# A change to a kernel

A Trainium2 kernel in raw Bass. Each change is traced through the code before it is run; then its result is given, and at the end why.

## The reference

~~~python
import numpy as np
import jax
import jax.numpy as jnp
def _softmax(x, axis=-1):
    return jax.nn.softmax(x, axis=axis)
def _gelu(x):
    return jax.nn.gelu(x, approximate=True)
def _silu(x):
    return jax.nn.silu(x)
def _sigmoid(x):
    return jax.nn.sigmoid(x)
def _layernorm(x, axis=-1, eps=1e-05):
    m = jnp.mean(x, axis=axis, keepdims=True)
    v = jnp.var(x, axis=axis, keepdims=True)
    return (x - m) / jnp.sqrt(v + eps)
def _scatter_add(tgt, idx, src, axis=0):
    return tgt.at[idx].add(src)
def _segment_sum(src, seg, n):
    return jax.ops.segment_sum(src, seg, n)
kernel_name = 'mk_adj_preln_d1_adj_r2_455312'
def setup_inputs(seed: int=0):
    np.random.seed(seed)
    _w = jnp.asarray
    def _rec_inputs():
        import jax
        import jax.numpy as jnp
        _gk = jax.random.key(seed)
        x = -0.0005207 + 1.001 * jax.random.normal(jax.random.fold_in(_gk, 1), (8192, 128), jnp.float32)
        _a = jax.random.bernoulli(jax.random.fold_in(_gk, 2), 0.000976562, (8192, 8192))
        _a = jnp.logical_or(_a, jnp.eye(8192, dtype=bool))
        _af = _a.astype(jnp.float32)
        _af = _af * jax.random.uniform(jax.random.fold_in(_gk, 3), (8192, 8192), jnp.float32, 0.05, 1)
        adj = _af
        return (x, adj)
    x, adj = _rec_inputs()
    def _L0_gnn_setup():
        import jax, jax.numpy as jnp
        import numpy as np
        ALPHA = 0.1
        N, F = (8192, 128)
        key = jax.random.key(seed)
        k1, k2, k3 = jax.random.split(key, 3)
        x = jax.random.normal(k1, (N, F), dtype=jnp.float32)
        adj = jax.random.uniform(k2, (N, N), dtype=jnp.float32)
        h = jax.random.normal(k3, (N, F), dtype=jnp.float32)
        return {'x': x, 'adj': adj, 'h': h}
    _L0_gnn_all = _L0_gnn_setup()
    _L0_gnn_in = {k: v for k, v in _L0_gnn_all.items() if k in ('h',)}
    del _L0_gnn_all
    return {'x': x, 'adj': adj, 'L0_gnn_h': _L0_gnn_in['h']}
def reference(x, adj, L0_gnn_h):
    import jax
    import jax.numpy as jnp
    def _L0_gnn_ref(x, adj, h):
        import jax, jax.numpy as jnp
        import numpy as np
        ALPHA = 0.1
        N, F = (8192, 128)
        return (1.0 - ALPHA) * (adj @ x) + ALPHA * h
    h = jnp.maximum(_layernorm(x, axis=-1), 0.0)
    x = x + _L0_gnn_ref(h, adj, L0_gnn_h)
    return x
_drawn_inputs = setup_inputs
def setup_inputs(seed=0):
    import zlib
    import numpy as np
    out = dict(_drawn_inputs(seed))
    spreads = {}
    factors = {}
    for name, (base, spread) in spreads.items():
        noise = np.random.default_rng([zlib.crc32(name.encode()), seed]).standard_normal(out[name].shape)
        drawn = base * np.exp(spread * noise) if base else spread * noise
        out[name] = jnp.asarray(drawn.astype(out[name].dtype))
    for name, factor in factors.items():
        out[name] = (out[name] * factor).astype(out[name].dtype)
    return out
~~~

## The kernel

This version passes the check below. Lines that stand in the diff are not repeated here, as marked.

~~~python
import concourse.bass as bass
from concourse import mybir
from contextlib import ExitStack
def gnn_layer_kernel(nc: bass.Bass, x: bass.AP, adj: bass.AP, L0_gnn_h: bass.AP, out: bass.AP):
    fp32 = mybir.dt.float32
    fp32r = mybir.dt.float32r
    ALU = mybir.AluOpType
    ACT = mybir.ActivationFunctionType
    ALPHA, EPS = 0.1, 1e-5
# ... lines 10 to 89 stand in the diff
    ctx = ExitStack()
# ... lines 91 to 140 stand in the diff
        res_summed = sem("res_summed")
# ... lines 142 to 462 stand in the diff
    import numpy as _np
    import concourse.bacc as _bacc
    from concourse import mybir as _mybir
    from concourse.bass_utils import run_bass_kernel_spmd as _run
    nc = _bacc.Bacc("TRN2", target_bir_lowering=False, num_devices=1)
    arrays, args = {}, []
    for name in _INS:
        a = _np.ascontiguousarray(inputs[name])
        arrays[f"in_{name}_dram"] = a
        args.append(nc.dram_tensor(f"in_{name}_dram", a.shape, _mybir.dt.from_np(a.dtype), kind="ExternalInput").ap())
    for i, (shape, dtype) in enumerate(_OUTS):
        dt = _mybir.dt.from_np(_np.dtype(dtype))
        args.append(nc.dram_tensor(f"out_{i}_dram", shape, dt, kind="ExternalOutput").ap())
    gnn_layer_kernel(nc, *args)
    r = _run(nc, [arrays], core_ids=[0])
    got = tuple(r.results[0][f"out_{i}_dram"] for i in range(len(_OUTS)))
    return got[0]
~~~

## The check

Each version is built for the chip and then run in the instruction-level simulator with its race detector on. The run must end, and the outputs must be finite and agree with the reference within bounds. A version can fail by a data race, a semaphore race, a deadlock, NaN or inf, wrong values, a read of memory that it has not written, or a refusal by the build. The simulator fills memory that was never written with NaN and refuses most reads of bytes that still belong to an earlier tile.

## Change 1, to the kernel above

~~~diff
--- before.py
+++ after.py
@@ -10,80 +10,49 @@
     P, QUAD = 128, 32
     N, F = x.shape
     NQ = P // QUAD
-    KQ = N // NQ
     CHUNK = 512
     CHUNKS = N // CHUNK
     BLOCKS = CHUNK // QUAD
-    W = 256
-    WINDOWS = KQ // W
-    TILES = W // QUAD
-    PAIRS = TILES // 2
+    W = 512
+    WINDOWS = N // NQ // W
+    PAIRS = W // QUAD // 2
     CPAIRS = WINDOWS * PAIRS
-    ADJ_RING = 4
-    AHEAD = ADJ_RING - 1
-    X_RING = 4
-    RING = 4
-    RAW_RING = 4
-    PLAIN_RING = 4
+    S = CHUNK // P
+    LOADED = 16 * NQ
+    ADJ_RING = 3
+    PLAIN_RING = 2
+    RAW_RING = 5
+    HIGH_RING = 4
+    TURN_RING = 2
+    LOW_LAG = 3
+    VECTOR_LAG = 2
     PIECES = 2
     PW = W // PIECES
-    S = CHUNK // P
-    LOADED = 16 * NQ
-    COPY_AT = 2
-    WRITE_AT = 5
-    STORE_AT = 6
-    FIRST_COPY_AT = 0
-    FIRST_WRITE_AT = 2
-    FIRST_STORE_AT = 3
-    def is_split(w, g):
-        return g >= 2 if w == 0 else g % 2 == 0 or (g == 1 and w in (2, 3, 5, 6))
-    def on_vector(w, g):
-        return g == 1 and w in (2, 5)
-    class Turn:
-        def __init__(self, chunks, windows):
-            self.chunks, self.windows = chunks, windows
-            pairs = [(v, g) for v in range(WINDOWS) for g in range(PAIRS)]
-            self.split = [(v, g) for v, g in pairs if is_split(windows[v], g)]
-            self.plain = [(v, g) for v, g in pairs if not is_split(windows[v], g)]
-            self.on_vector = [(v, g) for v, g in pairs if on_vector(windows[v], g)]
-            self.on_gpsimd = [(v, g) for v, g in self.split if (v, g) not in self.on_vector]
-    HALF = WINDOWS // 2
-    OPENING = [Turn([v % 2 for v in range(WINDOWS)], [b * HALF + v // 2 for v in range(WINDOWS)])
-               for b in range(2)]
-    REGULAR = Turn(None, list(range(WINDOWS)))
-    SPLITS, PLAINS = len(REGULAR.split), len(REGULAR.plain)
-    VECTORS, GPSIMDS = len(REGULAR.on_vector), len(REGULAR.on_gpsimd)
-    assert SPLITS % RING == 0 and SPLITS % RAW_RING == 0 and PLAINS % PLAIN_RING == 0
-    for turn in OPENING:
-        assert len(turn.split) == SPLITS and len(turn.on_vector) == VECTORS
-    assert not is_split(0, 0) and not is_split(WINDOWS - 1, PAIRS - 1)
-    assert not any(on_vector(w, PAIRS - 1) for w in range(WINDOWS))
-    def turn_of(b):
-        if isinstance(b, int) and b < 3:
-            return (OPENING + [REGULAR])[b], (OPENING[:1] + OPENING)[b]
-        return REGULAR, REGULAR
-    def place(b, v):
-        turn, _ = turn_of(b)
-        return (turn.chunks[v] if turn.chunks else b), turn.windows[v]
-    H_SPLIT, H_PLAIN = REGULAR.split, REGULAR.plain
-    MOMENTS_BEFORE = (2, 0)
-    ROOT_AT = (1, 0)
-    SCALES_AFTER = (3, 1)
-    def next_layernorm(b, v):
-        if isinstance(b, int) and b < 2 and v % 2 == 0 and turn_of(b)[0].windows[v] + 1 < WINDOWS:
-            return turn_of(b)[0].windows[v] + 1
-        return None
-    def pair(b, v, g):
-        return b * CPAIRS + v * PAIRS + g
-    def held_slot_before(split, b, v, g):
-        turn, before = turn_of(b)
-        pairs, earlier = (turn.split, before.split) if split else (turn.plain, before.plain)
-        i = pairs.index((v, g)) - (RING if split else PLAIN_RING)
-        if i >= 0:
-            return pair(b, *pairs[i])
-        return None if isinstance(b, int) and b == 0 else pair(b - 1, *earlier[i])
+    KINDS = ("PGGDGPGG" "PGGDGPGG" "PGGDGPPG" "PGGDGPGG")
+    SPLIT_K = [k for k in range(CPAIRS) if KINDS[k] != "P"]
+    PLAIN_K = [k for k in range(CPAIRS) if KINDS[k] == "P"]
+    assert KINDS[-1] == "G" and len(KINDS) == CPAIRS
+    ORDER = [(u, w * PAIRS + g) for w in range(WINDOWS) for u in range(2) for g in range(PAIRS)]
+    ORDER += [(u, k) for u in range(2, CHUNKS) for k in range(CPAIRS)]
+    PLACES = len(ORDER)
+    KIND = [KINDS[k] for _, k in ORDER]
+    SPLITS = [s for s in range(PLACES) if KIND[s] != "P"]
+    PLAINS = [s for s in range(PLACES) if KIND[s] == "P"]
+    POOLS = [s for s in range(PLACES) if KIND[s] == "G"]
+    VECTORS = [s for s in range(PLACES) if KIND[s] == "D"]
+    NTH_SPLIT = {s: i for i, s in enumerate(SPLITS)}
+    NTH_PLAIN = {s: i for i, s in enumerate(PLAINS)}
+    NTH_POOL = {s: i for i, s in enumerate(POOLS)}
+    NTH_VECTOR = {s: i for i, s in enumerate(VECTORS)}
+    END = {u: max(s for s in range(PLACES) if ORDER[s][0] == u) for u in range(CHUNKS)}
+    GROUPS = 8
+    TILES = 8
+    GP = TILES // 2
+    BEGIN = [None, 0, 6, 10, 20, 25, 36, 41]
+    ROOT_AFTER, RECIP_AFTER, SCALE_AFTER, H_AFTER, H_LOW_AFTER = 1, 2, 3, 6, 8
+    COPY_AFTER, BACK_AFTER, WRITE_AFTER, STORE_AFTER = 7, 10, 14, 18
     adj_v = adj.rearrange("(u j r) (q w c) -> u q w r j c", j=BLOCKS, r=QUAD, q=NQ, w=WINDOWS)
-    x_k = x.rearrange("(q w t c) f -> q w c t f", q=NQ, w=WINDOWS, c=QUAD)
+    x_k = x.rearrange("(q l t c) f -> q l c t f", q=NQ, l=GROUPS, c=QUAD)
     x_m = x.rearrange("(u p s) f -> u p s f", p=P, s=S)
     h_m = L0_gnn_h.rearrange("(u p s) f -> u p s f", p=P, s=S)
     out_m = out.rearrange("(u p s) f -> u p s f", p=P, s=S)
@@ -91,50 +60,56 @@
     with ctx:
         def sb(name, shape, dt=fp32):
             return ctx.enter_context(nc.sbuf_tensor(name, shape, dt))
+        def ps(name, shape):
+            return ctx.enter_context(nc.psum_tensor(name, shape, fp32))
         def sem(name):
             return ctx.enter_context(nc.semaphore(name))
         adj_sb = sb("adj_sb", [P, ADJ_RING, BLOCKS, W])
         plain_t = sb("plain_t", [P, PLAIN_RING, 2, CHUNK])
+        raw_at = -(-nc.sbuf_base // 32) * 32
         raw_t = sb("raw_t", [P, RAW_RING, 2, CHUNK])
-        a_hi = sb("a_hi", [P, RING, 2, CHUNK], fp32r)
-        a_lo = sb("a_lo", [P, RING, 2, CHUNK], fp32r)
-        x_sb = sb("x_sb", [P, X_RING, TILES, F])
-        h_plain = sb("h_plain", [P, PLAINS, 2, F])
-        h_hi = sb("h_hi", [P, SPLITS, 2, F], fp32r)
-        h_lo = sb("h_lo", [P, SPLITS, 2, F], fp32r)
-        acc_sb = sb("acc_sb", [P, CHUNK])
-        x_res = sb("x_res", [P, S, F])
-        h_res = sb("h_res", [P, S, F])
-        out_sb = sb("out_sb", [P, S, F])
+        a_lo = nc.alloc_sbuf_tensor_at("a_lo", [P, RAW_RING, 2, CHUNK], fp32r, offset=raw_at)
+        a_hi = sb("a_hi", [P, HIGH_RING, 2, CHUNK], fp32r)
+        h_plain = sb("h_plain", [P, len(PLAIN_K), 2, F])
+        h_hi = sb("h_hi", [P, len(SPLIT_K), 2, F], fp32r)
+        h_lo = sb("h_lo", [P, len(SPLIT_K), 2, F], fp32r)
+        scratch = sb("scratch", [P, 4, CHUNK])
         ident = sb("ident", [P, P])
+        eps = sb("eps", [P, 1])
         stats = sb("stats", [P, TILES, 6])
-        moments = sb("moments", [P, WINDOWS, TILES, 2])
-        var_eps = sb("var_eps", [P, WINDOWS, TILES])
-        root = sb("root", [P, WINDOWS, TILES])
-        recip = sb("recip", [P, TILES])
+        moments = sb("moments", [P, 2, TILES, 2])
+        root = sb("root", [P, 2, TILES])
+        recip = sb("recip", [P, 2, TILES])
+        var_eps = sb("var_eps", [P, TILES])
+        minus_mean = sb("minus_mean", [P, TILES])
         newton = sb("newton", [P, TILES])
-        rstd = sb("rstd", [P, WINDOWS, TILES])
-        shift = sb("shift", [P, WINDOWS, TILES])
-        acc = ctx.enter_context(nc.psum_tensor("acc", [P, 2, CHUNK], fp32))
-        back = ctx.enter_context(nc.psum_tensor("back", [P, S, F], fp32))
+        rstd = sb("rstd", [P, 2, TILES])
+        shift = sb("shift", [P, 2, TILES])
+        acc = ps("acc", [P, 2, CHUNK])
+        turned = ps("turned", [P, TURN_RING, 2, CHUNK])
+        back = ps("back", [P, 2, CHUNK])
+        x_sb = scratch[:, :, :].rearrange("p (l a) (t f) -> p l (a t) f", l=2, f=F)
+        acc_sb, x_res, h_res, out_sb = (scratch[:, i, :] for i in range(4))
         first_piece_loaded = [sem(f"first_piece_loaded{b}") for b in range(PIECES)]
-        last_piece_loaded = [sem(f"last_piece_loaded{b}") for b in range(PIECES)]
         window_loaded = [sem(f"window_loaded{w}") for w in range(ADJ_RING)]
-        x_loaded = [sem(f"x_loaded{w}") for w in range(WINDOWS)]
-        ident_zeroed = sem("ident_zeroed")
+        x_loaded = [sem(f"x_loaded{w}") for w in range(GROUPS)]
+        const_ready = sem("const_ready")
         ident_ready = sem("ident_ready")
-        stat_step = sem("stat_step")
-        var_ready = sem("var_ready")
+        stats_ready = sem("stats_ready")
+        moments_ready = sem("moments_ready")
         root_ready = sem("root_ready")
+        recip_ready = sem("recip_ready")
+        scale_step = sem("scale_step")
         scales_ready = sem("scales_ready")
         h_ready = sem("h_ready")
         h_hi_ready = sem("h_hi_ready")
         h_lo_ready = sem("h_lo_ready")
-        pair_transposed = sem("pair_transposed")
+        pair_turned = sem("pair_turned")
         a_hi_ready = sem("a_hi_ready")
-        a_lo_gpsimd = sem("a_lo_gpsimd")
-        a_lo_vector = sem("a_lo_vector")
-        pair_used = sem("pair_used")
+        low_by_pool = sem("low_by_pool")
+        low_by_vector = sem("low_by_vector")
+        pair_fed = sem("pair_fed")
+        low_used = sem("low_used")
         acc_copied = sem("acc_copied")
         turned_back = sem("turned_back")
         res_loaded = sem("res_loaded")
@@ -142,321 +117,301 @@
         out_ready = sem("out_ready")
         out_stored = sem("out_stored")
         block = ctx.enter_context(nc.Block())
-        def load_window(eng, quadrants, b, v):
-            u, w = place(b, v)
+        def load_window(eng, quadrants, v):
+            u, k = ORDER[v * PAIRS]
             for q in quadrants:
                 eng.dma_start(adj_sb[q * QUAD:(q + 1) * QUAD, v % ADJ_RING, :, :],
-                              adj_v[u, q, w]).then_inc(window_loaded[v % ADJ_RING], 16)
-        def load_in_pieces(eng, quadrants, b, v, loaded):
-            u, w = place(b, v)
-            for k in range(PIECES):
+                              adj_v[u, q, k // PAIRS]).then_inc(window_loaded[v % ADJ_RING], 16)
+        def load_first_window(eng, quadrants):
+            for b in range(PIECES):
                 for q in quadrants:
-                    eng.dma_start(adj_sb[q * QUAD:(q + 1) * QUAD, v % ADJ_RING, :, k * PW:(k + 1) * PW],
-                                  adj_v[u, q, w, :, :, k * PW:(k + 1) * PW]).then_inc(loaded[k], 16)
-        def wait_for_low_part(eng, b, v, g):
-            turn, _ = turn_of(b)
-            if (v, g) in turn.on_vector:
-                eng.wait_ge(a_lo_vector, b * VECTORS + turn.on_vector.index((v, g)) + 1)
+                    eng.dma_start(adj_sb[q * QUAD:(q + 1) * QUAD, 0, :, b * PW:(b + 1) * PW],
+                                  adj_v[0, q, 0, :, :, b * PW:(b + 1) * PW]).then_inc(first_piece_loaded[b], 16)
+        def wait_window_free(eng, v):
+            eng.wait_ge(pair_turned, (v - ADJ_RING + 1) * PAIRS)
+        def wait_low(eng, s):
+            if KIND[s] == "D":
+                eng.wait_ge(low_by_vector, NTH_VECTOR[s] + 1)
             else:
-                eng.wait_ge(a_lo_gpsimd, b * GPSIMDS + turn.on_gpsimd.index((v, g)) + 1)
+                eng.wait_ge(low_by_pool, NTH_POOL[s] + 1)
+        def pairs_of_group(lg):
+            return range(lg * GP, (lg + 1) * GP)
+        def h_tiles_made(lg):
+            return (lg + 1) * TILES
+        @block.sync
+        def _(sp):
+            def load_x_group(lg):
+                if lg >= 2:
+                    sp.wait_ge(h_ready, h_tiles_made(lg - 2))
+                for q in (0, 2, 1, 3):
+                    sp.dma_start(x_sb[q * QUAD:(q + 1) * QUAD, lg % 2, :, :], x_k[q, lg]).then_inc(x_loaded[lg], 16)
+            load_x_group(0)
+            load_first_window(sp, (0, 1))
+            load_x_group(1)
+            x_after_window = {2: (2,), 3: (3,), 4: (4, 5), 6: (6, 7)}
+            for v in range(1, PLACES // PAIRS):
+                if v >= ADJ_RING:
+                    wait_window_free(sp, v)
+                load_window(sp, (0, 1), v)
+                for lg in x_after_window.get(v, ()):
+                    load_x_group(lg)
         @block.gpsimd
         def _(pool):
-            nc.gpsimd.memset(ident[:, :], 0.0).then_inc(ident_zeroed, 1)
-            pool.wait_ge(ident_zeroed, 1)
+            steps = [0]
+            def step(ins):
+                steps[0] += 1
+                ins.then_inc(scale_step, 1)
+                pool.wait_ge(scale_step, steps[0])
+            def layernorm_scales(lg):
+                i = lg % 2
+                pool.wait_ge(moments_ready, lg + 1)
+                nc.gpsimd.tensor_scalar(var_eps[:, :], moments[:, i, :, 1], EPS, 1.0, ALU.add, ALU.mult)
+                step(nc.gpsimd.tensor_scalar(minus_mean[:, :], moments[:, i, :, 0], -1.0, 0.0, ALU.mult, ALU.add))
+                pool.wait_ge(recip_ready, lg + 1)
+                step(nc.gpsimd.tensor_tensor(newton[:, :], recip[:, i, :], recip[:, i, :], ALU.mult))
+                step(nc.gpsimd.tensor_tensor(newton[:, :], newton[:, :], var_eps[:, :], ALU.mult))
+                step(nc.gpsimd.tensor_scalar(newton[:, :], newton[:, :], -0.5, 1.5, ALU.mult, ALU.add))
+                step(nc.gpsimd.tensor_tensor(rstd[:, i, :], recip[:, i, :], newton[:, :], ALU.mult))
+                nc.gpsimd.tensor_tensor(shift[:, i, :], minus_mean[:, :], rstd[:, i, :],
+                                        ALU.mult).then_inc(scales_ready, 1)
+            def low_part(s):
+                i = NTH_SPLIT[s]
+                pool.wait_ge(a_hi_ready, i + 1)
+                nc.gpsimd.tensor_tensor(a_lo[:, i % RAW_RING, :, :], raw_t[:, i % RAW_RING, :, :],
+                                        a_hi[:, i % HIGH_RING, :, :].bitcast(fp32),
+                                        ALU.subtract).then_inc(low_by_pool, 1)
+            nc.gpsimd.memset(eps[:, :], EPS).then_inc(const_ready, 1)
+            nc.gpsimd.memset(ident[:, :], 0.0).then_inc(const_ready, 1)
+            pool.wait_ge(const_ready, 2)
             nc.gpsimd.affine_select(out=ident[:, :], in_=ident[:, :], compare_op=ALU.not_equal, fill=1.0,
                                     base=0, pattern=[[-1, P]], channel_multiplier=1).then_inc(ident_ready, 1)
-            def low_part(b, v, g):
-                i = turn_of(b)[0].split.index((v, g))
-                pool.wait_ge(a_hi_ready, b * SPLITS + i + 1)
-                nc.gpsimd.tensor_tensor(a_lo[:, i % RING, :, :], raw_t[:, i % RAW_RING, :, :],
-                                        a_hi[:, i % RING, :, :].bitcast(fp32), ALU.subtract).then_inc(a_lo_gpsimd, 1)
-            def low_part_of_h(k):
-                w, g = H_SPLIT[k]
-                pool.wait_ge(h_hi_ready, k + 1)
-                nc.gpsimd.tensor_tensor(h_lo[:, k, :, :], x_sb[:, w % X_RING, 2 * g:2 * g + 2, :],
-                                        h_hi[:, k, :, :].bitcast(fp32), ALU.subtract).then_inc(h_lo_ready, 1)
-            for b in range(2):
-                for v, g in OPENING[b].split:
-                    if v % 2 == 0:
-                        low_part_of_h(H_SPLIT.index((OPENING[b].windows[v], g)))
-                    if (v, g) in OPENING[b].on_gpsimd:
-                        low_part(b, v, g)
-            with pool.Fori(2, CHUNKS) as b:
-                for v, g in REGULAR.on_gpsimd:
-                    low_part(b, v, g)
-        @block.sync
-        def _(sp):
-            def load_x_window(w):
-                for q in (0, 2, 1, 3):
-                    sp.dma_start(x_sb[q * QUAD:(q + 1) * QUAD, w % X_RING, :, :], x_k[q, w]).then_inc(x_loaded[w], 16)
-            load_x_window(0)
-            load_in_pieces(sp, (0, 1), 0, 0, first_piece_loaded)
-            for b in range(2):
-                for v in range(WINDOWS):
-                    w = next_layernorm(b, v)
-                    if w is not None:
-                        if w >= X_RING:
-                            sp.wait_ge(h_ready, (w - X_RING + 1) * TILES)
-                            sp.wait_ge(h_lo_ready, sum(of <= w - X_RING for of, _ in H_SPLIT))
-                        load_x_window(w)
-                    if b or v:
-                        if b or v >= ADJ_RING:
-                            sp.wait_ge(pair_transposed, pair(b, v - ADJ_RING + 1, 0))
-                        load_window(sp, (0, 1), b, v)
-            with sp.Fori(2, CHUNKS - 1) as b:
-                for v in range(WINDOWS):
-                    sp.wait_ge(pair_transposed, pair(b, v - ADJ_RING + 1, 0))
-                    load_window(sp, (0, 1), b, v)
-            for v in range(WINDOWS):
-                sp.wait_ge(pair_transposed, pair(CHUNKS - 1, v - ADJ_RING + 1, 0))
-                if v < WINDOWS - 1:
-                    load_window(sp, (0, 1), CHUNKS - 1, v)
-                else:
-                    load_in_pieces(sp, (0, 1), CHUNKS - 1, v, last_piece_loaded)
+            layernorm_scales(0)
+            for s in range(PLACES):
+                for lg in range(1, GROUPS):
+                    if s == BEGIN[lg] + SCALE_AFTER:
+                        layernorm_scales(lg)
+                if KIND[s] == "G":
+                    low_part(s)
         @block.scalar
         def _(act):
-            load_in_pieces(act, (2, 3), 0, 0, first_piece_loaded)
-            load_window(act, (2, 3), 0, 1)
-            def load_ahead(b, v, last):
-                if isinstance(b, int) and b == 0 and v == 0:
-                    for ahead in range(2, AHEAD + 1):
-                        load_window(act, (2, 3), 0, ahead)
-                elif v + AHEAD < WINDOWS:
-                    act.wait_ge(pair_transposed, pair(b, v, 0))
-                    if last and v + AHEAD == WINDOWS - 1:
-                        load_in_pieces(act, (2, 3), b, v + AHEAD, last_piece_loaded)
-                    else:
-                        load_window(act, (2, 3), b, v + AHEAD)
-                elif not last:
-                    act.wait_ge(pair_transposed, pair(b, v, 0))
-                    load_window(act, (2, 3), b + 1, v + AHEAD - WINDOWS)
-            def take_root(w):
-                act.wait_ge(var_ready, w + 1)
-                nc.scalar.activation(root[:, w, :], var_eps[:, w, :], ACT.Sqrt).then_inc(root_ready, 1)
-            def make_h(w, g):
-                act.wait_ge(scales_ready, w + 1)
+            def take_root(lg):
+                act.wait_ge(moments_ready, lg + 1)
+                nc.scalar.activation(root[:, lg % 2, :], moments[:, lg % 2, :, 1], ACT.Sqrt,
+                                     bias=eps[:, :]).then_inc(root_ready, 1)
+            def make_h(k):
+                lg, j = k // GP, k % GP
+                act.wait_ge(scales_ready, lg + 1)
+                if KINDS[k] == "P":
+                    to = h_plain[:, PLAIN_K.index(k), :, :]
+                else:
+                    n = SPLIT_K.index(k)
+                    bank = n % 2
+                    to = back[:, bank, 0:2 * F].rearrange("p (t f) -> p t f", f=F)
+                    if n >= 2:
+                        act.wait_ge(h_lo_ready, n - 1)
                 for i in range(2):
-                    t = 2 * g + i
-                    x_tile = x_sb[:, w % X_RING, t, :]
-                    to = x_tile if is_split(w, g) else h_plain[:, H_PLAIN.index((w, g)), i, :]
-                    nc.scalar.activation(to, x_tile, ACT.Relu, bias=shift[:, w, t:t + 1],
-                                         scale=rstd[:, w, t:t + 1]).then_inc(h_ready, 1)
-                if is_split(w, g):
-                    act.wait_ge(h_ready, w * TILES + 2 * g + 2)
-                    nc.scalar.copy(h_hi[:, H_SPLIT.index((w, g)), :, :],
-                                   x_sb[:, w % X_RING, 2 * g:2 * g + 2, :]).then_inc(h_hi_ready, 1)
-            def high_part(b, v, g):
-                i = turn_of(b)[0].split.index((v, g))
-                act.wait_ge(pair_transposed, pair(b, v, g) + 1)
-                held = held_slot_before(True, b, v, g)
-                if held is not None:
-                    act.wait_ge(pair_used, held + 1)
-                nc.scalar.copy(a_hi[:, i % RING, :, :], raw_t[:, i % RAW_RING, :, :]).then_inc(a_hi_ready, 1)
-            def load_residual(u, very_first):
-                if not very_first:
+                    t = 2 * j + i
+                    last = nc.scalar.activation(to[:, i, :], x_sb[:, lg % 2, t, :], ACT.Relu,
+                                                bias=shift[:, lg % 2, t:t + 1], scale=rstd[:, lg % 2, t:t + 1])
+                    last.then_inc(h_ready, 1)
+                if KINDS[k] != "P":
+                    act.wait_ge(h_ready, 2 * k + 2)
+                    nc.scalar.copy(h_hi[:, n, :, :], to).then_inc(h_hi_ready, 1)
+            def high_part(s):
+                i = NTH_SPLIT[s]
+                act.wait_ge(pair_turned, s + 1)
+                if i >= HIGH_RING:
+                    before = SPLITS[i - HIGH_RING]
+                    act.wait_ge(pair_fed, before + 1)
+                    wait_low(act, before)
+                if KIND[s] == "D":
+                    raw = turned[:, NTH_VECTOR[s] % TURN_RING, :, :]
+                else:
+                    raw = raw_t[:, i % RAW_RING, :, :]
+                nc.scalar.copy(a_hi[:, i % HIGH_RING, :, :], raw).then_inc(a_hi_ready, 1)
+            def load_residual(u):
+                if u == 0:
+                    act.wait_ge(h_ready, h_tiles_made(GROUPS - 1))
+                else:
                     act.wait_ge(out_ready, u)
-                    act.wait_ge(out_stored, 16 * u)
-                act.dma_start(x_res[:, :, :], x_m[u]).then_inc(res_loaded, 16)
-                act.dma_start(h_res[:, :, :], h_m[u]).then_inc(res_loaded, 16)
-            def copy_acc(u, parity, very_first):
-                act.wait_ge(pair_used, pair(1, WINDOWS - 1, 0) if very_first else pair(u + 1, 0, 0))
-                if not very_first:
+                act.dma_start(x_res.rearrange("p (s f) -> p s f", f=F), x_m[u]).then_inc(res_loaded, 16)
+                act.dma_start(h_res.rearrange("p (s f) -> p s f", f=F), h_m[u]).then_inc(res_loaded, 16)
+            def copy_acc(u):
+                act.wait_ge(low_used, NTH_SPLIT[END[u]] + 1)
+                if u > 0:
                     act.wait_ge(turned_back, u)
-                nc.scalar.copy(acc_sb[:, :], acc[:, parity, :]).then_inc(acc_copied, 1)
+                nc.scalar.copy(acc_sb, acc[:, u % 2, :]).then_inc(acc_copied, 1)
             def store(u):
                 act.wait_ge(out_ready, u + 1)
-                act.dma_start(out_m[u], out_sb[:, :, :]).then_inc(out_stored, 16)
-            def split_turn(b, parity, last=False):
-                opening = isinstance(b, int) and b < 2
-                for v in range(WINDOWS):
-                    load_ahead(b, v, last)
-                    if isinstance(b, int) and b == 1 and v == 0:
-                        load_residual(0, True)
-                    elif not opening and v == 0 and not (isinstance(b, int) and b == 2):
-                        load_residual(b - 1, False)
-                    for g in range(PAIRS):
-                        if opening and v % 2 == 0:
-                            make_h(place(b, v)[1], g)
-                        if is_split(place(b, v)[1], g):
-                            high_part(b, v, g)
-                        if next_layernorm(b, v) is not None and g == ROOT_AT[b > 0 or v > 0]:
-                            take_root(next_layernorm(b, v))
-                    if isinstance(b, int) and b == 2 and v == FIRST_COPY_AT:
-                        copy_acc(0, 0, True)
-                    if not opening and v == COPY_AT:
-                        copy_acc(b - 1, 1 - parity, False)
-                    if isinstance(b, int) and b == 2 and v == FIRST_STORE_AT:
-                        store(0)
-                        load_residual(1, False)
-                    elif not opening and v == STORE_AT:
-                        store(b - 1)
-                        if last:
-                            load_residual(b, False)
+                act.dma_start(out_m[u], out_sb.rearrange("p (s f) -> p s f", f=F)).then_inc(out_stored, 16)
+            load_first_window(act, (2, 3))
+            for v in range(1, ADJ_RING):
+                load_window(act, (2, 3), v)
             take_root(0)
-            for b in range(4):
-                split_turn(b, b % 2)
-            with act.Fori(2, CHUNKS // 2 - 1) as two:
-                split_turn(2 * two, 0)
-                split_turn(2 * two + 1, 1)
-            split_turn(CHUNKS - 2, 0)
-            split_turn(CHUNKS - 1, 1, last=True)
-            copy_acc(CHUNKS - 1, 1, False)
-            store(CHUNKS - 1)
+            for s in range(PLACES + STORE_AFTER):
+                if s % PAIRS == 0 and ADJ_RING <= s // PAIRS + ADJ_RING - 1 < PLACES // PAIRS:
+                    wait_window_free(act, s // PAIRS + ADJ_RING - 1)
+                    load_window(act, (2, 3), s // PAIRS + ADJ_RING - 1)
+                for lg in range(1, GROUPS):
+                    if s == BEGIN[lg] + ROOT_AFTER:
+                        take_root(lg)
+                for k in pairs_of_group(0):
+                    if s == k:
+                        make_h(k)
+                for lg in range(1, GROUPS):
+                    for k in pairs_of_group(lg):
+                        if s == (k if lg == 1 else BEGIN[lg] + H_AFTER + k % GP):
+                            make_h(k)
+                if s in NTH_SPLIT:
+                    high_part(s)
+                for u in range(CHUNKS):
+                    if s == END[u] + COPY_AFTER:
+                        if u == 0:
+                            load_residual(0)
+                        copy_acc(u)
+                    if s == END[u] + STORE_AFTER:
+                        store(u)
+                        if u + 1 < CHUNKS:
+                            load_residual(u + 1)
             act.wait_ge(out_stored, 16 * CHUNKS)
         @block.vector
         def _(dve):
-            steps = [0]
-            def step(ins):
-                steps[0] += 1
-                ins.then_inc(stat_step, 1)
-                dve.wait_ge(stat_step, steps[0])
-            def layernorm_moments(w):
-                dve.wait_ge(x_loaded[w], LOADED)
+            def layernorm_moments(lg):
+                dve.wait_ge(x_loaded[lg], LOADED)
                 for t in range(TILES):
-                    last = nc.vector.bn_stats(stats[:, t, :], x_sb[:, w % X_RING, t, :])
-                step(last)
+                    last = nc.vector.bn_stats(stats[:, t, :], x_sb[:, lg % 2, t, :])
+                last.then_inc(stats_ready, 1)
+                dve.wait_ge(stats_ready, lg + 1)
+                if lg >= 2:
+                    dve.wait_ge(scales_ready, lg - 1)
                 for t in range(TILES):
-                    last = nc.vector.bn_aggr(moments[:, w, t, :], stats[:, t, :])
-                step(last)
-                nc.vector.tensor_scalar(var_eps[:, w, :], moments[:, w, :, 1], EPS, None,
-                                        ALU.add).then_inc(var_ready, 1)
-            def layernorm_scales(w):
-                dve.wait_ge(root_ready, w + 1)
-                step(nc.vector.reciprocal(recip[:, :], root[:, w, :]))
-                step(nc.vector.tensor_tensor(newton[:, :], var_eps[:, w, :], recip[:, :], ALU.mult))
-                step(nc.vector.tensor_tensor(newton[:, :], newton[:, :], root[:, w, :], ALU.add))
-                step(nc.vector.tensor_scalar(newton[:, :], newton[:, :], 0.5, None, ALU.mult))
-                step(nc.vector.reciprocal(rstd[:, w, :], newton[:, :]))
-                nc.vector.scalar_tensor_tensor(out=shift[:, w, :], in0=moments[:, w, :, 0], scalar=-1.0,
-                                               in1=rstd[:, w, :], op0=ALU.mult,
-                                               op1=ALU.mult).then_inc(scales_ready, 1)
-            def transpose_pair(b, v, g):
-                turn, before = turn_of(b)
-                if (v, g) in turn.split:
-                    i = turn.split.index((v, g))
+                    last = nc.vector.bn_aggr(moments[:, lg % 2, t, :], stats[:, t, :])
+                last.then_inc(moments_ready, 1)
+            def layernorm_recip(lg):
+                dve.wait_ge(root_ready, lg + 1)
+                nc.vector.reciprocal(recip[:, lg % 2, :], root[:, lg % 2, :]).then_inc(recip_ready, 1)
+            def low_part_of_h(k):
+                n = SPLIT_K.index(k)
+                dve.wait_ge(h_hi_ready, n + 1)
+                made = back[:, n % 2, 0:2 * F].rearrange("p (t f) -> p t f", f=F)
+                nc.vector.tensor_tensor(h_lo[:, n, :, :], made, h_hi[:, n, :, :].bitcast(fp32),
+                                        ALU.subtract).then_inc(h_lo_ready, 1)
+            def turn_pair(s):
+                g = s % PAIRS
+                slot = s // PAIRS % ADJ_RING
+                if s < PAIRS:
+                    if g % (PAIRS // PIECES) == 0:
+                        dve.wait_ge(first_piece_loaded[g // (PAIRS // PIECES)], LOADED)
+                elif g == 0:
+                    loads = s // PAIRS // ADJ_RING + (slot > 0)
+                    dve.wait_ge(window_loaded[slot], loads * LOADED)
+                blocks = adj_sb[:, slot, :, 2 * g * QUAD:2 * (g + 1) * QUAD]
+                if KIND[s] == "P":
+                    i = NTH_PLAIN[s]
+                    to = plain_t[:, i % PLAIN_RING, :, :]
+                    if i >= PLAIN_RING:
+                        dve.wait_ge(pair_fed, PLAINS[i - PLAIN_RING] + 1)
+                elif KIND[s] == "G":
+                    i = NTH_SPLIT[s]
                     to = raw_t[:, i % RAW_RING, :, :]
                     if i >= RAW_RING:
-                        wait_for_low_part(dve, b, *turn.split[i - RAW_RING])
-                    elif not (isinstance(b, int) and b == 0):
-                        wait_for_low_part(dve, b - 1, *before.split[i - RAW_RING])
-                else:
-                    i = turn.plain.index((v, g))
-                    to = plain_t[:, i % PLAIN_RING, :, :]
-                    held = held_slot_before(False, b, v, g)
-                    if held is not None:
-                        dve.wait_ge(pair_used, held + 1)
-                blocks = adj_sb[:, v % ADJ_RING, :, 2 * g * QUAD:2 * (g + 1) * QUAD]
+                        dve.wait_ge(low_used, i - RAW_RING + 1)
+                else:
+                    to = turned[:, NTH_VECTOR[s] % TURN_RING, :, :]
                 nc.vector.transpose(to.rearrange("p t (j r) -> p t j r", r=QUAD),
-                                    blocks.rearrange("p j (t c) -> p t j c", c=QUAD)).then_inc(pair_transposed, 1)
-            def low_part(b, v, g):
-                i = turn_of(b)[0].split.index((v, g))
-                dve.wait_ge(a_hi_ready, b * SPLITS + i + 1)
-                nc.vector.tensor_tensor(a_lo[:, i % RING, :, :], raw_t[:, i % RAW_RING, :, :],
-                                        a_hi[:, i % RING, :, :].bitcast(fp32), ALU.subtract).then_inc(a_lo_vector, 1)
-            def transpose_window(b, v, pieces=None):
-                turn, _ = turn_of(b)
-                if pieces is None:
-                    loads = b * (WINDOWS // ADJ_RING) + v // ADJ_RING + (v % ADJ_RING > 0)
-                    dve.wait_ge(window_loaded[v % ADJ_RING], loads * LOADED)
-                for g in range(PAIRS):
-                    if pieces is not None and g % (PAIRS // PIECES) == 0:
-                        dve.wait_ge(pieces[g // (PAIRS // PIECES)], LOADED)
-                    w = next_layernorm(b, v)
-                    if w is not None and g == MOMENTS_BEFORE[b > 0 or v > 0]:
-                        layernorm_moments(w)
-                    transpose_pair(b, v, g)
-                    if g > 0 and (v, g - 1) in turn.on_vector:
-                        low_part(b, v, g - 1)
-                    if w is not None and g == SCALES_AFTER[b > 0 or v > 0]:
-                        layernorm_scales(w)
+                                    blocks.rearrange("p j (t c) -> p t j c", c=QUAD)).then_inc(pair_turned, 1)
+            def low_part(s):
+                i = NTH_SPLIT[s]
+                dve.wait_ge(a_hi_ready, i + 1)
+                if i >= RAW_RING:
+                    dve.wait_ge(low_used, i - RAW_RING + 1)
+                nc.vector.tensor_tensor(a_lo[:, i % RAW_RING, :, :], turned[:, NTH_VECTOR[s] % TURN_RING, :, :],
+                                        a_hi[:, i % HIGH_RING, :, :].bitcast(fp32),
+                                        ALU.subtract).then_inc(low_by_vector, 1)
             def write_out(u):
                 dve.wait_ge(res_loaded, 32 * (u + 1))
-                nc.vector.scalar_tensor_tensor(out=x_res[:, :, :], in0=h_res[:, :, :], scalar=ALPHA,
-                                               in1=x_res[:, :, :], op0=ALU.mult, op1=ALU.add).then_inc(res_summed, 1)
+                dve.wait_ge(turned_back, u + 1)
+                nc.vector.scalar_tensor_tensor(out=back[:, 0, :], in0=back[:, 0, :], scalar=1.0 - ALPHA,
+                                               in1=x_res, op0=ALU.mult, op1=ALU.add).then_inc(res_summed, 1)
                 dve.wait_ge(res_summed, u + 1)
-                dve.wait_ge(turned_back, u + 1)
-                nc.vector.scalar_tensor_tensor(out=out_sb[:, :, :], in0=back[:, :, :], scalar=1.0 - ALPHA,
-                                               in1=x_res[:, :, :], op0=ALU.mult, op1=ALU.add).then_inc(out_ready, 1)
+                if u > 0:
+                    dve.wait_ge(out_stored, 16 * u)
+                nc.vector.scalar_tensor_tensor(out=out_sb, in0=h_res, scalar=ALPHA, in1=back[:, 0, :],
+                                               op0=ALU.mult, op1=ALU.add).then_inc(out_ready, 1)
             layernorm_moments(0)
-            layernorm_scales(0)
-            for b in range(3):
-                for v in range(WINDOWS):
-                    transpose_window(b, v, None if b or v else first_piece_loaded)
-                    if b == 2 and v == FIRST_WRITE_AT:
-                        write_out(0)
-                    if b == 2 and v == WRITE_AT:
-                        write_out(1)
-            with dve.Fori(3, CHUNKS - 1) as b:
-                for v in range(WINDOWS):
-                    transpose_window(b, v)
-                    if v == WRITE_AT:
-                        write_out(b - 1)
-            for v in range(WINDOWS):
-                transpose_window(CHUNKS - 1, v, last_piece_loaded if v == WINDOWS - 1 else None)
-                if v == WRITE_AT:
-                    write_out(CHUNKS - 2)
-            write_out(CHUNKS - 1)
+            layernorm_recip(0)
+            for s in range(PLACES + WRITE_AFTER + 1):
+                if s < PLACES:
+                    turn_pair(s)
+                if s >= VECTOR_LAG and s - VECTOR_LAG in NTH_VECTOR:
+                    low_part(s - VECTOR_LAG)
+                for lg in range(1, GROUPS):
+                    if s == BEGIN[lg]:
+                        layernorm_moments(lg)
+                    if s == BEGIN[lg] + RECIP_AFTER:
+                        layernorm_recip(lg)
+                for k in range(CPAIRS):
+                    lg = k // GP
+                    if s == (k if lg < 2 else BEGIN[lg] + H_LOW_AFTER + k % GP) and KINDS[k] != "P":
+                        low_part_of_h(k)
+                for u in range(CHUNKS):
+                    if s == END[u] + WRITE_AFTER:
+                        write_out(u)
         @block.tensor
         def _(pe):
-            def multiply_plain(b, v, g, parity):
-                u, w = place(b, v)
-                pe.wait_ge(pair_transposed, pair(b, v, g) + 1)
-                i_slot = turn_of(b)[0].plain.index((v, g)) % PLAIN_RING
+            def feed(s):
+                u, k = ORDER[s]
+                if u >= 2 and k == 0:
+                    pe.wait_ge(acc_copied, u - 1)
+                if KIND[s] == "P":
+                    pe.wait_ge(pair_turned, s + 1)
+                    if u == 0:
+                        pe.wait_ge(h_ready, 2 * k + 2)
+                    slot = NTH_PLAIN[s] % PLAIN_RING
+                    for i in range(2):
+                        last = nc.tensor.matmul(acc[:, u % 2, :], h_plain[:, PLAIN_K.index(k), i, :],
+                                                plain_t[:, slot, i, :], start=(k == 0 and i == 0), stop=False)
+                else:
+                    n = SPLIT_K.index(k)
+                    slot = NTH_SPLIT[s] % HIGH_RING
+                    pe.wait_ge(a_hi_ready, NTH_SPLIT[s] + 1)
+                    if u == 0:
+                        pe.wait_ge(h_hi_ready, n + 1)
+                    for i in range(2):
+                        nc.tensor.matmul(acc[:, u % 2, :], h_hi[:, n, i, :], a_hi[:, slot, i, :],
+                                         start=(k == 0 and i == 0), stop=False)
+                    if u == 0:
+                        pe.wait_ge(h_lo_ready, n + 1)
+                    for i in range(2):
+                        last = nc.tensor.matmul(acc[:, u % 2, :], h_lo[:, n, i, :], a_hi[:, slot, i, :],
+                                                start=False, stop=False)
+                last.then_inc(pair_fed, 1)
+            def feed_low(s):
+                u, k = ORDER[s]
+                wait_low(pe, s)
+                slot = NTH_SPLIT[s] % RAW_RING
                 for i in range(2):
-                    t = 2 * g + i
-                    if isinstance(b, int) and b < 2 and v % 2 == 0:
-                        pe.wait_ge(h_ready, w * TILES + t + 1)
-                    last = nc.tensor.matmul(acc[:, parity, :], h_plain[:, H_PLAIN.index((w, g)), i, :],
-                                            plain_t[:, i_slot, i, :],
-                                            start=(w == 0 and t == 0), stop=(w == WINDOWS - 1 and t == TILES - 1))
-                last.then_inc(pair_used, 1)
-            def multiply_split(b, v, g, parity):
-                u, w = place(b, v)
-                k = H_SPLIT.index((w, g))
-                n = turn_of(b)[0].split.index((v, g))
-                makes_h = isinstance(b, int) and b < 2 and v % 2 == 0
-                if makes_h:
-                    pe.wait_ge(h_hi_ready, k + 1)
-                pe.wait_ge(a_hi_ready, b * SPLITS + n + 1)
-                for i in range(2):
-                    nc.tensor.matmul(acc[:, parity, :], h_hi[:, k, i, :], a_hi[:, n % RING, i, :],
-                                     start=False, stop=False)
-                if makes_h:
-                    pe.wait_ge(h_lo_ready, k + 1)
-                for i in range(2):
-                    nc.tensor.matmul(acc[:, parity, :], h_lo[:, k, i, :], a_hi[:, n % RING, i, :],
-                                     start=False, stop=False)
-                wait_for_low_part(pe, b, v, g)
-                for i in range(2):
-                    last = nc.tensor.matmul(acc[:, parity, :], h_hi[:, k, i, :], a_lo[:, n % RING, i, :],
-                                            start=False, stop=False)
-                last.then_inc(pair_used, 1)
-            def turn_back(u, very_first):
+                    last = nc.tensor.matmul(acc[:, u % 2, :], h_hi[:, SPLIT_K.index(k), i, :], a_lo[:, slot, i, :],
+                                            start=False, stop=(s == END[u] and i == 1))
+                last.then_inc(low_used, 1)
+            def turn_back(u):
                 pe.wait_ge(acc_copied, u + 1)
-                if not very_first:
+                if u == 0:
+                    pe.wait_ge(ident_ready, 1)
+                else:
                     pe.wait_ge(out_ready, u)
-                columns = acc_sb[:, :].rearrange("f (p s) -> f s p", s=S)
-                for s in range(S):
-                    last = nc.tensor.transpose(back[:, s, :], columns[:, s, :], ident[:, :])
+                columns = acc_sb.rearrange("f (p s) -> f s p", s=S)
+                for i in range(S):
+                    last = nc.tensor.transpose(back[:, 0, i * F:(i + 1) * F], columns[:, i, :], ident[:, :])
                 last.then_inc(turned_back, 1)
-            def multiply_turn(b, parity):
-                opening = isinstance(b, int) and b < 2
-                if not opening:
-                    pe.wait_ge(acc_copied, b - 1)
-                for v in range(WINDOWS):
-                    for g in range(PAIRS):
-                        multiply = multiply_split if is_split(place(b, v)[1], g) else multiply_plain
-                        multiply(b, v, g, v % 2 if opening else parity)
-                    if v == COPY_AT and not opening:
-                        turn_back(b - 1, False)
-            multiply_turn(0, None)
-            multiply_turn(1, None)
-            pe.wait_ge(ident_ready, 1)
-            turn_back(0, True)
-            with pe.Fori(1, CHUNKS // 2) as two:
-                multiply_turn(2 * two, 0)
-                multiply_turn(2 * two + 1, 1)
-            turn_back(CHUNKS - 1, False)
+            for s in range(PLACES + BACK_AFTER + 1):
+                if s < PLACES:
+                    feed(s)
+                if s >= LOW_LAG and s - LOW_LAG in NTH_SPLIT:
+                    feed_low(s - LOW_LAG)
+                for u in range(CHUNKS):
+                    if s == END[u] + BACK_AFTER:
+                        turn_back(u)
 _INS = ['x', 'adj', 'L0_gnn_h']
 _OUTS = [((8192, 128), 'float32')]
 def kernel(**inputs):
~~~

### Trace

1. The diff, hunk by hunk.
 - Constants: W goes 256 to 512, WINDOWS is 8192/4/512 = 4, PAIRS 8, CPAIRS 32. The rings are ADJ 3, PLAIN 2, RAW 5, HIGH 4, TURN 2. A flat `ORDER` has 512 places.
 - Buffers: `a_lo` overlays `raw_t` through `raw_at`. `scratch` holds `x_sb` as well as `acc_sb`, `x_res`, `h_res`, `out_sb`. `eps`, `minus_mean` and PSUM `turned` are new, and `back` grows to two banks.
 - Semaphores: `const_ready`, `moments_ready`, `recip_ready`, `scale_step`, `pair_turned`, `low_by_pool`, `low_by_vector`, `pair_fed`, `low_used`.
 - Sync: loads of adj and of x groups.
 - GpSimd: layernorm scales, constants, low parts.
 - Scalar: root with `bias=eps[:, :]`, h, high parts, residual, store.
 - Vector: moments, reciprocal, transposes, D low parts, output.
 - Tensor: `feed`, `feed_low` three places later, `turn_back`.

2. Space. adj_sb 98304, plain_t 8192, raw_t 20480, a_hi 16384. KINDS has 9 P and 23 others: h_plain 9216, h_hi plus h_lo 47104. scratch 8192, ident 512, small tensors about 704 with padding. The sum is 209088 bytes per partition against about 208 KiB, so it fits with about 3.7 KB left. PSUM holds acc 2 banks, turned 4, back 2, which is 8 exactly.

3. Do the x and adj column maps agree? An adj column is w*512 + 64g + 32i + c = 64k + 32i + c. x row l*256 + t*32 + c with l = k//4 and t = 2(k%4)+i gives the same number. END[0] = 55, END[1] = 63, END[2] = 95, END[15] = 511.

4. Raw and low sharing. A G pair with split index i writes `raw_t[i % 5]` after `low_used >= i-4`, so the reader of low part i-5 is done. Scalar copies it into a_hi, and `a_hi_ready` gates the in-place subtract on GpSimd. A D pair writes `a_lo[i % 5]` after the same `low_used` wait. At i = 5 the wait is 1, at i = 22 it is 18. Overwriting a_hi waits for `pair_fed` of split i-4 (h products) and `wait_low` (subtract). `feed_low` reads a_lo and h_hi, never a_hi, so those two waits suffice.

5. `turned` has slots of two whole banks. Its users are the transpose, the scalar copy after `pair_turned`, and the vector subtract after `a_hi_ready`. A slot recurs two D pairs later, beyond several `low_used` waits that rest on `low_by_vector`. No two engines meet in a bank. The transposes write 4-byte elements, which the Trainium skill's PSUM page requires of VectorE writes.

6. `back` during h making. Split n uses bank n % 2, and `act.wait_ge(h_lo_ready, n - 1)` means h_lo 0..n-2 are finished. `turn_back(0)` writes bank 0 after `acc_copied`, which needs the last `low_used` of chunk 0. PE reached that after every `h_lo_ready` wait of chunk 0, so the bank is free.

7. The scratch overlay. x group 2 overwrites slot 0 after `h_ready >= 8`, group 7 after 48. `load_residual(0)` waits for 64, so no x tile is still read when x_res and h_res are filled. `acc_sb` is written after that on the same engine.

8. Could the layernorm schedule hang? Group 2 loads after window 2 once h_ready is 8 (scalar place 3), and its moments run at place 6. Groups 4 and 5 follow window 4 (`pair_turned` 16) and need h_ready 24 and 32, reached at scalar places 15 and 19, before moments at 20 and 25. Groups 6 and 7 follow window 6 (`pair_turned` 32) and need 40 and 48, reached at 29 and 34, before 36 and 41. h of group 7 is made at 47..50 and fed from 52. No cycle appears.

9. Layernorm scale operands. `var_eps` and `minus_mean` are written and read on GpSimd beyond a `step` wait. `recip` comes through `recip_ready`. `moments` and `rstd` slots are reused only behind `scales_ready` or the x-load chain. The Newton formula recip*(1.5 - 0.5*recip²*var) is right.

10. Who writes `eps` before the scalar engine reads it? The writer is `nc.gpsimd.memset(eps[:, :], EPS).then_inc(const_ready, 1)`. The reader is `nc.scalar.activation(root[...], moments[...], ACT.Sqrt, bias=eps[:, :])`. The only wait in `take_root` is `act.wait_ge(moments_ready, lg + 1)`. For lg = 0 the scalar engine has earlier issued only DMAs with no waits.
 - `moments_ready` = 1 comes from VectorE, whose prior waits are `x_loaded[0] >= 64` and its own `stats_ready >= 1`. `x_loaded[0]` is raised by sync DMAs for group 0, which wait for nothing.
 - None of this chain touches GpSimd. The only `const_ready` wait is `pool.wait_ge(const_ready, 2)`, on GpSimd itself.
 - The memset stands inside the block, in its own engine stream. The skill's architecture overview says that engines run in parallel and synchronise only through semaphores.
 So the first root's read of `eps` and the memset are unordered. In time the memset probably wins, since x needs a DMA of about 2 µs, but that is timing and not an order. Later roots are ordered, since x group 2 needs h_ready, hence scales_ready from GpSimd, issued after the memset.

11. The other constant, `ident`: `turn_back(0)` has `pe.wait_ge(ident_ready, 1)`, so that one is covered.

12. Output tail. For u = 0, copy at 62, turn back at 65, write at 69, store at 73. For u = 1, copy at 70 waits `turned_back` 1, turn back at 73 waits `out_ready` 1, write at 77 waits `res_loaded` 64 and `out_stored` 16. The order is sound. Each vector instruction there takes one PSUM input.

13. Weighing: space, banks, rings and schedule hold on the printed lines. The one fault found is the missing order between the GpSimd memset of `eps` and the first scalar Sqrt. It holds on every run, since no semaphore path exists, and it comes very early. Values would probably be right, so the race detector should be what reports it. The forecast is a data race on `eps`.

Verdict before the run: it fails with a data race (chance of passing: 5 in 100).

### Result

The version failed with a data race.

~~~text
RaceCondition: Single-core race (core 0)
READ(eps) without proper synchronization with prior op WRITE(eps) which is Pool instruction #5, but this READ is only synchronized with Pool instructions through #4.
Prior Instruction I-284 :  PL Memset out=[dt.float32@eps_set:[[1, 128], [1, 1]]] mode=Const constant=925353388  update:S[const_ready]++1
Current Instruction I-1021 : ACT Activation wait:S[moments_ready]>=1 out=[dt.float32@root_set:[[16, 128], [1, 8]]] in=[dt.float32@moments_set+1:[[32, 128], [2, 8]], dt.float32@eps_set:[[1, 128], [1, 1]], 1, 0] func=ActivationFunctionType.Sqrt  update:S[root_ready]++1
~~~

## Trying a fix

Step 10 found this fault. The message's WRITE is Pool instruction #5, the memset I-284 that raises `const_ready`; its READ is the Sqrt I-1021, waiting only for `moments_ready` >= 1. The scalar engine needs a `const_ready` wait before `take_root(0)`; later roots follow in program order.

~~~diff
--- before.py
+++ after.py
@@ -248,4 +248,5 @@
             for v in range(1, ADJ_RING):
                 load_window(act, (2, 3), v)
+            act.wait_ge(const_ready, 2)
             take_root(0)
             for s in range(PLACES + STORE_AFTER):
~~~

A count of 2 covers both GpSimd memsets, so `eps` is written before any root, and no increment of `const_ready` is left uncounted. The memsets wait for nothing, so no cycle arises, and the initial adj loads are issued before the wait. The remaining risk is a fault that the early stop hid, perhaps in the overlay of `a_lo` on `raw_t` or in the shared `scratch`; their waits look complete on the printed lines. Chance of passing: 84 in 100.

The patched version passed the check.

The run confirms that the added wait removes the reported race; the patched version was not run on a chip. The patch cures the fault, and the Sqrt keeps its `eps` bias. The count of 2 also makes the first root wait for the memset of `ident`, which it does not read. The wait could equally stand inside `take_root`.

## Why change 1 failed

The deciding rule is that engines are ordered only through semaphores. It comes from the Trainium skill's architecture overview. Before the change no such order was needed: VectorE added `EPS` as an immediate into `var_eps`, `var_ready` carried that write to ScalarE, and the Sqrt took no bias tile.

A chip has the same missing order: the Sqrt could take whatever bytes `eps` held as its bias. The x load and the statistics probably make the memset win, but that is timing only and was not run on a chip.

The trace in hindsight. The forecast was right, and step 10 decided it.

One reason in step 10 is false: "Later roots are ordered, since x group 2 needs h_ready". Root 1 uses x group 1, which loads with no wait, and `moments_ready` 2 needs nothing from GpSimd. Root 1 is ordered because `take_root(1)` stands at place 1, after `make_h(0)` at place 0 has waited for `scales_ready` 1, which GpSimd raises after its `const_ready` wait.

The recounts hold: 209088 bytes, 9 plain and 23 split pairs, END 55 and 63, output places 62 to 77. The pass of the patched version settles, for the simulator, the doubts on rings, overlay and schedule in steps 4 to 9 and 12.

To carry over. When a change turns an instruction's immediate constant into an SBUF tile filled by another engine, follow the first reader's waits back to that fill, and check the first trip by itself, since later trips may be ordered by waits the first does not have.
